# A change to a kernel

A Trainium2 kernel in raw Bass. Each change is traced through the code before it is run; then its result is given, and at the end why.

## The inputs

From the reference program:

~~~python
kernel_name = 'mk_hybrid_d1_jaxref_r4_d6ac92'
~~~

The reference program's inputs, by name, type and shape:

~~~text
L0_attn_a_x: float32 [8, 512, 256]
L0_attn_a_qk_w: float32 [256, 512]
L0_attn_a_qk_b: float32 [512]
L0_attn_a_lepe_w: float32 [3, 256, 256]
L0_attn_a_lepe_b: float32 [256]
L0_attn_b_ln1_w: float32 [256]
L0_attn_b_ln1_b: float32 [256]
L0_attn_b_ln2_w: float32 [256]
L0_attn_b_ln2_b: float32 [256]
L0_attn_b_time_decay: float32 [256]
L0_attn_b_time_first: float32 [256]
L0_attn_b_time_mix_k: float32 [1, 1, 256]
L0_attn_b_time_mix_v: float32 [1, 1, 256]
L0_attn_b_time_mix_r: float32 [1, 1, 256]
L0_attn_b_w_key: float32 [256, 256]
L0_attn_b_w_value: float32 [256, 256]
L0_attn_b_w_recept: float32 [256, 256]
L0_attn_b_w_output: float32 [256, 256]
L0_attn_b_f_time_mix_k: float32 [1, 1, 256]
L0_attn_b_f_time_mix_r: float32 [1, 1, 256]
L0_attn_b_f_w_key: float32 [256, 1024]
L0_attn_b_f_w_recept: float32 [256, 256]
L0_attn_b_f_w_value: float32 [1024, 256]
L0_ffn_gate_w: float32 [8, 256]
L0_ffn_w1: float32 [8, 256, 512]
L0_ffn_w2: float32 [8, 512, 256]
L0_ffn_w3: float32 [8, 256, 512]
~~~

## The kernel

This version passes the check below. Parts that the changes do not touch are left out, as marked.

~~~python
import concourse.bass as bass
# ... lines 2 to 7 stand in the diff
ACT = mybir.ActivationFunctionType
AXX = mybir.AxisListType.X
P = 128
B, N, C = 8, 512, 256
TB = N // P
T = B * TB
KC = C // P
HEADS, HD = 8, C // 8
LT = 3
EX, H = 8, 512
HC = H // P
TOPK = 2
NBLK = TOPK * B * N // P + EX - 1
ROWS = T * P + P
# ... lines 22 to 35 left out
def wait_count(engine, sem, value):
    if isinstance(value, int) and value <= 0:
        return
    engine.wait_ge(sem, value)
def wait_apart(engine, sem, value, passed):
    wait_count(engine, sem, value)
    engine.sem_inc(passed, 1)
class OwnSteps:
    def __init__(self, engine, sem, per_round):
        self.engine, self.sem, self.per_round = engine, sem, per_round
# ... lines 46 to 49 left out
    def link(self, ins, passed=None):
        self.k += 1
        ins.then_inc(self.sem, 1)
        self.engine.wait_ge(self.sem, self.base + self.k)
        if passed is not None:
            self.engine.sem_inc(passed, 1)
# ... lines 56 to 69 left out
def stage_constants(nc, ident, head_mask, block_mask, neg_half, tables):
    with ExitStack() as ctx:
        made = ctx.enter_context(nc.semaphore("const_made"))
        zeros = ctx.enter_context(nc.sbuf_tensor("zeros", [P, C], F32))
        cleared = ctx.enter_context(nc.semaphore("const_cleared"))
        written = ctx.enter_context(nc.semaphore("const_written"))
        block = ctx.enter_context(nc.Block())
        @block.gpsimd
        def _(pool):
            nc.gpsimd.memset(neg_half[:], -0.5).then_inc(made, 1)
            nc.gpsimd.memset(ident[:], 0.0).then_inc(made, 1)
            nc.gpsimd.memset(head_mask[:], 1.0 / N).then_inc(made, 1)
            nc.gpsimd.memset(block_mask[:], 1.0 / float(N) ** 0.5).then_inc(made, 1)
            pool.wait_ge(made, 4)
            nc.gpsimd.affine_select(out=ident[:], in_=ident[:], compare_op=ALU.not_equal, fill=1.0, base=0,
                                    pattern=[[-1, P]], channel_multiplier=1).then_inc(made, 1)
            pair = HD // 2
            nc.gpsimd.affine_select(out=head_mask[:], in_=head_mask[:], compare_op=ALU.is_ge, fill=0.0, base=0,
                                    pattern=[[-pair, HEADS]], channel_multiplier=1).then_inc(made, 1)
            bm = block_mask[:].rearrange("p (g e) -> p g e", e=HD)
            nc.gpsimd.affine_select(out=bm, in_=bm, compare_op=ALU.is_ge, fill=0.0, base=0,
                                    pattern=[[-HD, P // HD], [0, HD]], channel_multiplier=1).then_inc(made, 1)
            pool.wait_ge(made, 7)
            nc.gpsimd.affine_select(out=head_mask[:], in_=head_mask[:], compare_op=ALU.is_ge, fill=0.0,
                                    base=pair - 1, pattern=[[pair, HEADS]], channel_multiplier=-1).then_inc(made, 1)
            nc.gpsimd.affine_select(out=bm, in_=bm, compare_op=ALU.is_ge, fill=0.0, base=HD - 1,
                                    pattern=[[HD, P // HD], [0, HD]], channel_multiplier=-1).then_inc(made, 1)
            pool.wait_ge(made, 9)
        @block.vector
        def _(dve):
            nc.vector.memset(zeros[:], 0.0).then_inc(cleared, 1)
        @block.sync
        def _(sp):
            sp.wait_ge(cleared, 1)
            for table in tables:
# ... lines 105 to 120 stand in the diff
        qk_bias = sb("a_qk_bias", [P, 4])
        lepe_s = sb("a_lepe_s", [P, LT, KC, C])
        lepe_bias = sb("a_lepe_bias", [P, 1, C])
# ... lines 124 to 152 left out
        x0_in, x_in, w_in, wg_in, tab_in = sem("a_x0_in"), sem("a_x_in"), sem("a_w_in"), sem("a_wg_in"), sem("a_tab_in")
        own_dve, own_pool = sem("a_own_dve"), sem("a_own_pool")
        var_ready, rstd_ready, xn_ready = sem("a_var_ready"), sem("a_rstd_ready"), sem("a_xn_ready")
# ... lines 156 to 160 left out
        v_ready, x1_ready = sem("a_v_ready"), sem("a_x1_ready")
# ... lines 162 to 168 stand in the diff
        def round_next(b):
# ... lines 170 to 173 left out
        def _(sp):
            xv = x_dram.rearrange("b (t p) c -> p (b t) c", p=P)
            sp.dma_start(x[:, 0:TB, :], xv[:, 0:TB, :]).then_inc(x0_in, 16)
            sp.dma_start(qk_raw[:], qk_w.rearrange("(k p) n -> p k n", p=P)).then_inc(w_in, 16)
            sp.dma_start(qk_bias[:].rearrange("p (h two) -> p h two", two=2),
                         qk_b.rearrange("(h i two) -> i h two", h=2, two=2)).then_inc(w_in, 16)
            sp.dma_start(x[:, TB:2 * TB, :], xv[:, TB:2 * TB, :]).then_inc(x1_in, 16)
            sp.dma_start(lepe_s[:], lepe_w.rearrange("t (k p) n -> p t k n", p=P)).then_inc(wl_in, 16)
            sp.dma_start(x[:, 2 * TB:, :], xv[:, 2 * TB:, :]).then_inc(x_in, 16)
            def store(b, par):
                sp.wait_ge(x1_ready, 2 * b + 2)
                sp.dma_start(token_rows(x_dram_out, b), sequence_tiles(x, b)).then_inc(x_stored, 16)
                sp.wait_ge(xg_ready, b + 1)
                sp.dma_start(token_rows(normed_dram, b), xg[:]).then_inc(xg_stored, 16)
            over_batches(sp, store)
            sp.wait_ge(x_stored, 16 * B)
            sp.wait_ge(xg_stored, 16 * B)
        @block.scalar
        def _(act):
# ... lines 193 to 214 left out
            act.wait_ge(w_in, 32)
# ... lines 216 to 232 left out
        def _(pool):
            own = OwnSteps(pool, own_pool, 4)
            def rstd(mvt, ready, done):
                own.link(nc.gpsimd.tensor_scalar(mvt[:, :, 1], mvt[:, :, 1], EPS, None, ALU.add))
                nc.gpsimd.tensor_tensor(mvt[:, :, 1], mvt[:, :, 1], neg_half[:, 0:TB], ALU.pow).then_inc(done, 1)
# ... lines 238 to 241 left out
            pool.wait_ge(var_ready, 1)
            rstd(mv, var_ready, rstd_ready)
            pool.wait_ge(tab_in, 48)
            pool.wait_ge(xn_ready, 1)
            add_bias(0)
            own.pad()
# ... lines 248 to 257 stand in the diff
                nc.gpsimd.tensor_tensor(qA[:], el[:, 0:2, :], cos_s[:].to_broadcast([P, 2, N]), ALU.mult)
                nc.gpsimd.tensor_tensor(qB[:, 0, :], el[:, 1, :], nsin_s[:], ALU.mult)
# ... lines 260 to 269 stand in the diff
            over_batches(pool, period)
            own.round(B + 1)
            pool.wait_ge(var2_ready, B)
            rstd(mv2, var2_ready, rstd2_ready)
        @block.vector
        def _(dve):
            own = OwnSteps(dve, own_dve, 8)
# ... lines 277 to 283 stand in the diff
            def normalise(dst, mvt, b, done):
# ... lines 285 to 287 left out
                last.then_inc(done, 1)
# ... lines 289 to 294 left out
            dve.wait_ge(w_in, 32)
# ... lines 296 to 362 left out
        def _(pe):
# ... lines 364 to 391 left out
            def period(b, par):
# ... lines 393 to 411 left out
                if not is_last(b):
                    pe.wait_ge(xn_ready, b + 2)
# ... lines 414 to 441 left out
                        last.then_inc(attn_done, 1)
# ... lines 443 to 449 stand in the diff
            return ctx.enter_context(nc.sbuf_tensor(name, shape, dt))
        def sem(name):
            return ctx.enter_context(nc.semaphore(name))
        top = sb(tag + "r_top", [P, T, 8])
# ... lines 454 to 460 stand in the diff
        rz = sb(tag + "r_rz", [P, T])
# ... lines 462 to 466 left out
        before = sb(tag + "r_before", [P, P])
# ... lines 468 to 472 left out
        endp = sb(tag + "r_endp", [P, EX])
        base = sb(tag + "r_base", [P, EX, 1])
        place = sb(tag + "r_place", [P, EX, T])
# ... lines 476 to 482 stand in the diff
        blk = sb(tag + "r_blk", [P, 2, TOPK, T])
        lane = sb(tag + "r_lane", [P, P])
# ... lines 485 to 491 stand in the diff
        spare = sb(tag + "r_spare", [P, BLOCKS])
# ... lines 493 to 502 stand in the diff
                           allow_small_or_imprecise_dtypes=True).then_inc(made, 1)
            nc.gpsimd.iota(row0[:], pattern=[[P, BLOCKS], [0, EX]], base=0, channel_multiplier=0,
# ... lines 505 to 508 left out
            nc.gpsimd.memset(before[:], 1.0).then_inc(made, 1)
# ... lines 510 to 518 left out
                           allow_small_or_imprecise_dtypes=True).then_inc(made, 1)
# ... lines 520 to 525 stand in the diff
                    pool.wait_ge(sent_used, g - 1)
                ids = token[:, g * CH:(g + 1) * CH].unsqueeze(2).to_broadcast([P, CH, BLOCKS])
# ... lines 528 to 538 stand in the diff
            pe.wait_ge(both_ready, 1)
            m = both[:].rearrange("p e t -> p (e t)")
            nc.tensor.matmul(bank[0][:, 0:EX * T], before[:], m, start=True, stop=True)
            nc.tensor.matmul(bank[1][:, 0:EX * T], ones[:], m, start=True, stop=True).then_inc(count_done, 1)
            out = bank[2][:, 0:2 * BLOCKS]
            for g in range(T // CH):
                pe.wait_ge(row_hot_ready, g + 1)
                pe.wait_ge(scores_sent, g + 1)
                pe.wait_ge(tokens_sent, g + 1)
                for k in range(TOPK):
                    for j in range(CH):
                        first, final = g == k == j == 0, g == T // CH - 1 and k == TOPK - 1 and j == CH - 1
                        last = nc.tensor.matmul(out, row_hot[g % 2][:, k, j, :],
                                                sent[g % 2][:, k, j, :, :].rearrange("p a b -> p (a b)"),
                                                start=first, stop=final)
                last.then_inc(sent_used, 1)
        @block.vector
        def _(dve):
# ... lines 557 to 560 left out
            for t in range(T):
                last = nc.vector.max_index(topi[:, t, :], top[:, t, :], logits[:, t, :])
            nc.vector.tensor_tensor(d2[:], top[:, :, 1], top[:, :, 0], ALU.subtract)
# ... lines 564 to 569 stand in the diff
                last = nc.vector.tensor_tensor(hot[:, k, :, :], idx[:, k:k + 1, :].to_broadcast([P, EX, T]),
# ... lines 571 to 587 stand in the diff
            own.link(nc.vector.tensor_tensor(place[:], incl[:], tot[:], ALU.subtract))
            own.link(nc.vector.tensor_tensor(place[:], place[:], base[:].to_broadcast([P, EX, T]), ALU.add))
            own.link(nc.vector.tensor_tensor(place[:], place[:], bank[0][:, 0:EX * T].rearrange("p (e t) -> p e t", t=T),
                                             ALU.add))
            own.link(nc.vector.tensor_tensor(prod[:], hot[:], place[:].unsqueeze(1).to_broadcast([P, TOPK, EX, T]), ALU.mult))
            own.link(nc.vector.tensor_reduce(posf[:], prod[:].rearrange("p k e t -> p k t e"), AXX, ALU.add))
            own.link(nc.vector.tensor_copy(posi[:, 0], posf[:]))
# ... lines 595 to 605 stand in the diff
                for k in range(TOPK):
                    last = nc.vector.tensor_tensor(
                        block_hot[g % 2][:, k], blk[:, 0, k, tiles].unsqueeze(2).to_broadcast([P, CH, BLOCKS]),
# ... lines 609 to 621 left out
            dve.wait_ge(sent_used, T // CH)
# ... lines 623 to 626 left out
def over_blocks(engine, body):
# ... lines 628 to 630 left out
    with engine.Fori(3, NBLK - 3, 2) as i:
        body(i, 1)
# ... lines 633 to 667 stand in the diff
            return ctx.enter_context(nc.sbuf_tensor(name, shape, dt))
# ... lines 669 to 675 stand in the diff
        y = [sb(tag + f"m_y{i}", [P, C]) for i in range(2)]
        gather_token = [sb(tag + f"m_gather_token{i}", [P, 1], U32) for i in range(2)]
# ... lines 678 to 684 stand in the diff
                                                         sem(tag + "m_xT_ready"), sem(tag + "m_y_evac"))
        block = ctx.enter_context(nc.Block())
        def column(t, i):
            return t[:, bass.ds(i, 1)] if not isinstance(i, int) else t[:, i:i + 1]
        @block.gpsimd
        def _(pool):
# ... lines 691 to 705 stand in the diff
            gather(0, 0)
# ... lines 707 to 717 left out
            pool.wait_ge(added, 16 * NBLK)
        @block.scalar
        def _(act):
            def evacuate_h(i, par):
                act.wait_ge(th_done, i + 1)
                wait_count(act, y_done, i - 1)
                nc.scalar.activation(hT[par][:].rearrange("p k t -> p (k t)"), th_bank[par][:], ACT.Copy).then_inc(th_evac, 1)
            def step(i, par):
                act.wait_ge(a_done, i + 1)
                wait_count(act, h_ready, i - 1)
                nc.scalar.activation(g[par][:], a_bank[par][:], ACT.Silu).then_inc(silu_done, 1)
                if not is_first(i):
                    evacuate_h(i - 1, 1 - par)
            over_blocks(act, step)
            evacuate_h(NBLK - 1, 0)
        @block.vector
        def _(dve):
# ... lines 735 to 741 stand in the diff
                    dve.wait_ge(added, 16 * (i - 1))
                nc.vector.tensor_scalar(y[par][:], y_bank[:, 0:C], column(row_score, i), None, ALU.mult).then_inc(y_evac, 1)
            evacuate_x(0, 0)
            def step(i, par):
                dve.wait_ge(silu_done, i + 1)
                dve.wait_ge(b_done, i + 1)
                wait_count(dve, th_done, i - 1)
                nc.vector.tensor_tensor(h[par][:], g[par][:], b_bank[par][:], ALU.mult).then_inc(h_ready, 1)
# ... lines 750 to 756 left out
        def _(pe):
            def transpose_x(i, par):
                pe.wait_ge(loaded[par], 8 * (i - par) + 16)
                wait_count(pe, xT_ready, i)
# ... lines 761 to 763 left out
            def expert_of(i):
                return pe.value_load(block_expert[0:1, bass.ds(i, 1)] if not isinstance(i, int) else block_expert[0:1, i:i + 1],
# ... lines 766 to 775 stand in the diff
                wait_count(pe, th_evac, i - 1)
                for k in range(HC):
                    last = nc.tensor.transpose(th_bank[par][:, k * P:(k + 1) * P], h[par][:, k * P:(k + 1) * P], ident[:])
                last.then_inc(th_done, 1)
            def down(i, par, e):
                pe.wait_ge(th_evac, i + 1)
                wait_count(pe, y_evac, i)
                for k in range(HC):
                    last = nc.tensor.matmul(y_bank[:, 0:C], hT[par][:, k, :], weights(w2_s, e)[:, k * C:(k + 1) * C],
# ... lines 785 to 801 stand in the diff
                    down(i - 1, 1 - par, expert_of(i - 1))
            over_blocks(pe, step)
            transpose_h(NBLK - 1, 0)
# ... lines 805 to 811 stand in the diff
            return ctx.enter_context(nc.sbuf_tensor("b_" + name, shape, dt))
        def sem(name):
            return ctx.enter_context(nc.semaphore("b_" + name))
# ... lines 815 to 829 left out
        al, be = sb("al", [P, KC, N + 1]), sb("be", [P, KC, N + 1])
# ... lines 831 to 834 left out
        xg, xgT = sb("xg", [P, TB, C]), sb("xgT", [P, KC, N])
        w_in, v_in, prep = sem("w_in"), sem("v_in"), sem("prep")
# ... lines 837 to 845 stand in the diff
        kvr_done, kvr_evac, s_ready, d2_ready, expd = sem("kvr_done"), sem("kvr_evac"), sem("s_ready"), sem("d2_ready"), sem("expd")
        dv_ready, ev_ready, sg_ready, g_ready = sem("dv_ready"), sem("ev_ready"), sem("sg_ready"), sem("g_ready")
        wo_done, xb_ready, xn2_ready, mix2_ready = sem("wo_done"), sem("xb_ready"), sem("xn2_ready"), sem("mix2_ready")
        fk_done, h_relu, h_ready, fr_done = sem("fk_done"), sem("h_relu"), sem("h_ready"), sem("fr_done")
        fs_ready, fs2_ready, vk_done, sum_ready, x3_ready, xg_ready = (sem("fs_ready"), sem("fs2_ready"), sem("vk_done"),
                                                                       sem("sum_ready"), sem("x3_ready"), sem("xg_ready"))
        block = ctx.enter_context(nc.Block())
# ... lines 853 to 873 left out
        def _(sp):
            def load_x(b):
                sp.dma_start(sequence_tiles(x, b), token_rows(x_from, b)).then_inc(x_in[min(b, 2)], 16)
            load_x(0)
            load_x(1)
            for dst, src in ((wk_s, w_key), (wv_s, w_value), (wr_s, w_recept), (wo_s, w_output), (wf_s, f_w_recept),
                             (fk_s, f_w_key), (fv_s, f_w_value)):
                sp.dma_start(dst[:], src.rearrange("(k p) n -> p k n", p=P)).then_inc(w_in, 16)
            for i in range(KC):
                sp.dma_start(gate_s[:, i, :], gate_w[:, i * P:(i + 1) * P].rearrange("e p -> p e"),
                             allow_slow_non_contiguous=True).then_inc(w_in, 16)
            for b in range(2, B):
                load_x(b)
            def store(b):
                sp.wait_ge(x3_ready, b + 1)
                sp.dma_start(token_rows(x_to, b), sequence_tiles(x, b)).then_inc(x_stored, 16)
                sp.wait_ge(xg_ready, b + 1)
                sp.dma_start(token_rows(normed_dram, b), xg[:]).then_inc(xg_stored, 16)
            over_periods(sp, store)
            sp.wait_ge(x_stored, 16 * B)
            sp.wait_ge(xg_stored, 16 * B)
        @block.scalar
        def _(act):
# ... lines 897 to 922 left out
            def exponential(b, step):
# ... lines 924 to 935 left out
                elif step == 4:
                    nc.scalar.activation(e2[:], e2[:], ACT.Exp, scale=-1.0).then_inc(expd, 1)
                else:
                    act.wait_ge(expd, 6 * b + 4)
                    nc.scalar.activation(e1[:], e1[:], ACT.Exp, scale=-1.0).then_inc(expd, 1)
            def hidden(b):
# ... lines 942 to 953 left out
                for h in range(2):
                    act.wait_ge(fr_done, 2 * b + h + 1)
                    nc.scalar.activation(fs[:, h, :], xb_[4 + h][:], ACT.Tanh, scale=0.5).then_inc(fs_ready, 1)
            def gate_part(b):
# ... lines 958 to 963 left out
                nc.scalar.activation(sequence_tiles(logits, b - 1),
                                     tbk[0][:, 0:TB * EX].rearrange("p (t e) -> p t e", e=EX),
                                     ACT.Copy).then_inc(t_emptied, 1)
            def carry(b):
# ... lines 968 to 974 stand in the diff
                last.then_inc(a_ready, 1)
# ... lines 976 to 998 left out
# ... lines 999 to 1005 stand in the diff
            def norm_begun(b, value):
                rstd(mv, var_ready, rstd_ready, b + 1, value)
            def norm_begun1(b, value):
# ... lines 1009 to 1018 stand in the diff
                nc.gpsimd.tensor_tensor(dv[:], d2[:], v[:], ALU.mult).then_inc(dv_ready, 1)
            def entering_value(b):
# ... lines 1021 to 1033 stand in the diff
            norm_begun1(0, 2)
# ... lines 1035 to 1041 left out
            def period(b):
                done = 4 if static(b, 0) else 4 * b + 3
                if static(b, B - 1):
                    done = 4 * (B - 2) + 3 + 2
                rstd(mv2, var2_ready, rstd2_ready, b + 1, done + 1)
                if not static(b, 0):
                    rstd(mvg, varg_ready, rstdg_ready, b, done + 2)
                    done = done + 1
# ... lines 1050 to 1057 left out
                if has_next(b, 2):
                    norm_begun1(b + 2, done + 3)
# ... lines 1060 to 1069 stand in the diff
            rstd(mvg, varg_ready, rstdg_ready, B, 4 * (B - 2) + 3 + 4 + 1)
        @block.vector
        def _(dve):
            f, m_, e_, r_, w_, g_ = (OwnSteps(dve, sm, n) for sm, n in ((own_f, 3), (own_m, 1), (eps_ready, 1), (own_r, 3),
                                                                        (own_w, 1), (own_g, 1)))
            m2 = OwnSteps(dve, sem("own_m2"), 1)
# ... lines 1076 to 1082 stand in the diff
            def normalise(dst, src, mvt):
# ... lines 1084 to 1097 left out
            def begin_xn(b):
                dve.wait_ge(rstd1_ready, b + 1)
                normalise(xn, lambda j: a[:, j, :], lambda j: mv1[:, j, :]).then_inc(xn_ready, 1)
            def mixes(own, src, outs, b, done):
                own.round(b)
                own.link(nc.vector.tensor_tensor(dT[:], src[:, :, 1:N + 1], src[:, :, 0:N], ALU.subtract))
                for dst, m in outs:
# ... lines 1105 to 1107 left out
                    last.then_inc(done, 1)
# ... lines 1109 to 1112 left out
            def exponent_scan(b):
                dve.wait_ge(kvr_evac, 6 * b + 2)
# ... lines 1115 to 1231 left out
        def _(pe):
# ... lines 1233 to 1281 left out
            def period(b):
# ... lines 1283 to 1297 left out
                if has_next(b, 1):
                    pe.wait_ge(kvr_evac, 6 * b + 12)
                else:
                    pe.wait_ge(xb_ready, 2 * b + 2)
                    pe.wait_ge(sum_ready, b)
# ... lines 1303 to 1310 left out
                wait_count(pe, fs_ready, 2 * b)
# ... lines 1312 to 1315 left out
                if has_next(b, 2):
                    pe.wait_ge(xn_ready, b + 3)
# ... lines 1318 to 1321 left out
def build(nc, x_in, qk_w, qk_b, lepe_w, lepe_b, ln1_w, ln1_b, ln2_w, ln2_b, time_decay, time_first, mix_k, mix_v, mix_r,
          w_key, w_value, w_recept, w_output, f_mix_k, f_mix_r, f_w_key, f_w_recept, f_w_value, gate_w, w1, w2, w3,
          cos_t, sin_t, out):
    x_mid = nc.dram_tensor("x_rows", (ROWS, C), F32, kind="Internal").ap()
    normed = nc.dram_tensor("normed_rows", (ROWS, C), F32, kind="Internal").ap()
    with ExitStack() as ctx:
        def sb(name, shape, dt=F32):
            return ctx.enter_context(nc.sbuf_tensor(name, shape, dt))
        logits = sb("logits", [P, T, EX])
        ident = sb("ident", [P, P])
        head_mask = sb("head_mask", [P, HEADS])
# ... lines 1333 to 1346 stand in the diff
        "L0_attn_b_w_key", "L0_attn_b_w_value", "L0_attn_b_w_recept", "L0_attn_b_w_output", "L0_attn_b_f_time_mix_k",
        "L0_attn_b_f_time_mix_r", "L0_attn_b_f_w_key", "L0_attn_b_f_w_recept", "L0_attn_b_f_w_value",
        "L0_ffn_gate_w", "L0_ffn_w1", "L0_ffn_w2", "L0_ffn_w3"]
def kernel(**inputs):
# ... lines 1351 to 1359 left out
    for name, a in [(n, inputs[n]) for n in _INS] + [("rope_cos", _np.cos(angles)), ("rope_sin", _np.sin(angles))]:
        a = _np.ascontiguousarray(a)
        arrays[f"in_{name}"] = a
        args.append(nc.dram_tensor(f"in_{name}", a.shape, _mybir.dt.from_np(a.dtype), kind="ExternalInput").ap())
    args.append(nc.dram_tensor("out_x", (ROWS, C), F32, kind="ExternalOutput").ap())
# ... lines 1365 to 1367 left out
~~~

## The check

Each version is built for the chip and then run in the instruction-level simulator with its race detector on. The run must end, and the outputs must be finite and agree with the reference within bounds. A version can fail by a data race, a semaphore race, a deadlock, NaN or inf, wrong values, a read of memory that it has not written, or a refusal by the build. The simulator fills memory that was never written with NaN and refuses most reads of bytes that still belong to an earlier tile. The race detector takes semaphore waits and drains, with what follows from them, as order. Queue order serves between TensorE's matmuls and transposes, except in the row-tile case below; on another engine it does not order a compute instruction's write after an earlier compute instruction's read, whatever the distance. It also counts as data races, when nothing orders them, two engines on one PSUM bank and 32-partition quadrant, reads included; two matmuls from different row tiles of one tiling mode into one bank and quadrant; and two Pool instructions in which different Q7 cores both read or both write the same 16 partitions, the cores being counted from each operand's start partition. A wait on an engine's compute instruction covers its earlier compute instructions. Most reads of SBUF or PSUM bytes last written under another tensor's name are refused, padding included.

## Change 1, to the kernel above

~~~diff
--- before.py
+++ after.py
@@ -2,6 +2,7 @@
 from concourse import mybir
 from contextlib import ExitStack
 F32 = mybir.dt.float32
+F32R = mybir.dt.float32r
 I32 = mybir.dt.int32
 U32 = mybir.dt.uint32
 ALU = mybir.AluOpType
@@ -105,16 +106,18 @@
                 sp.dma_start(table[T * P:ROWS, :], zeros[:]).then_inc(written, 16)
             sp.wait_ge(written, 16 * len(tables))
 def phase_attention(nc, x_dram, qk_w, qk_b, lepe_w, lepe_b, gate_w, cos_t, sin_t,
-                    normed_dram, x_dram_out, logits, ident, head_mask, block_mask, neg_half, bank):
+                    normed_dram, x_dram_out, logits, ident, head_mask, block_mask, neg_half, bank, passed):
     tb0, tb1, q0, q1, q2, q3, l0, l1 = bank
     q, tbk, lb = [q0, q1, q2, q3], [tb0, tb1], [l0, l1]
     ORDER = (2, 3, 0, 1)
     proj = {2: q0, 3: q1, 0: q2, 1: q3}
+    sems = []
     with ExitStack() as ctx:
         def sb(name, shape, dt=F32):
             return ctx.enter_context(nc.sbuf_tensor(name, shape, dt))
         def sem(name):
-            return ctx.enter_context(nc.semaphore(name))
+            sems.append(nc.alloc_semaphore(name))
+            return sems[-1]
         x = sb("a_x", [P, T, C])
         qk_raw = sb("a_qk_raw", [P, KC, 2 * C])
         qk_s = sb("a_qk_s", [P, KC, 4, P])
@@ -162,7 +165,6 @@
         var2_ready, rstd2_ready, xg_ready = sem("a_var2_ready"), sem("a_rstd2_ready"), sem("a_xg_ready")
         w_ready = sem("a_w_ready")
         x_stored, xg_stored = sem("a_x_stored"), sem("a_xg_stored")
-        passed_dve, passed_pool = sem("a_passed_dve"), sem("a_passed_pool")
         block = ctx.enter_context(nc.Block())
         def round_gate(b):
             return 4 * b - 1 if not (isinstance(b, int) and b == B) else 4 * B - 2
@@ -248,10 +250,10 @@
             def period(b, par):
                 own.round(b + 1)
                 if not is_last(b):
-                    wait_apart(pool, var_ready, b + 2, passed_pool)
+                    wait_apart(pool, var_ready, b + 2, passed["pool"])
                     rstd(mv, var_ready, rstd_ready)
                 if not is_first(b):
-                    wait_apart(pool, var2_ready, b, passed_pool)
+                    wait_apart(pool, var2_ready, b, passed["pool"])
                     rstd(mv2, var2_ready, rstd2_ready)
                 pool.wait_ge(q_ready, b + 1)
                 wait_count(pool, attn_done, 2 * b)
@@ -260,10 +262,10 @@
                 own.link(nc.gpsimd.tensor_tensor(qB[:, 1, :], el[:, 0, :], sin_s[:], ALU.mult))
                 nc.gpsimd.tensor_tensor(qr[:], qA[:], qB[:], ALU.add).then_inc(qr_ready, 1)
                 if not is_last(b):
-                    wait_apart(pool, xn_ready, b + 2, passed_pool)
+                    wait_apart(pool, xn_ready, b + 2, passed["pool"])
                     add_bias(b + 1)
                 for h in range(2):
-                    wait_apart(pool, v_ready, 2 * b + h + 1, passed_pool)
+                    wait_apart(pool, v_ready, 2 * b + h + 1, passed["pool"])
                     xt = x[:, bass.ds(b * TB + 2 * h, 2), :] if not isinstance(b, int) else x[:, b * TB + 2 * h:b * TB + 2 * h + 2, :]
                     nc.gpsimd.tensor_tensor(xt, xt, v[:, h, :, :], ALU.add).then_inc(x1_ready, 1)
                 own.pad()
@@ -277,7 +279,7 @@
             def statistics(bnt, mvt, b, done):
                 for j in range(TB):
                     last = nc.vector.bn_stats(bnt[:, j, :], tile_of(x, b, j))
-                own.link(last, passed_dve)
+                own.link(last, passed["dve"])
                 for j in range(TB):
                     last = nc.vector.bn_aggr(mvt[:, j, :], bnt[:, j, :])
                 last.then_inc(done, 1)
@@ -443,7 +445,10 @@
             over_batches(pe, period)
             gate_transposes(B)
             gate_products(B)
-def phase_route(nc, tag, logits, row_token, row_score, block_expert, bank):
+    nc.clear_and_free_semaphores(sems)
+    nc.all_engine_barrier()
+def phase_route(nc, tag, logits, row_token, row_score, block_expert, weights, bank, passed):
+    w1, w2, w3, up_hi, up_lo, w2_s, w2_in = weights
     BLOCKS = NBLK
     with ExitStack() as ctx:
         def sb(name, shape, dt=F32):
@@ -454,7 +459,6 @@
         topi = sb(tag + "r_topi", [P, T, 8], U32)
         idx = sb(tag + "r_idx", [P, TOPK, T])
         diff = sb(tag + "r_diff", [P, T, EX])
-        prob = sb(tag + "r_prob", [P, T, EX])
         d2 = sb(tag + "r_d2", [P, T])
         p2 = sb(tag + "r_p2", [P, T])
         tot_p = sb(tag + "r_tot_p", [P, T])
@@ -476,7 +480,6 @@
         prod = sb(tag + "r_prod", [P, TOPK, EX, T])
         posf = sb(tag + "r_posf", [P, TOPK, T])
         row0 = sb(tag + "r_row0", [1, BLOCKS, EX])
-        past = sb(tag + "r_past", [1, BLOCKS, EX])
         ebf = sb(tag + "r_ebf", [1, BLOCKS])
         score = sb(tag + "r_score", [P, TOPK, T])
         posi = sb(tag + "r_posi", [P, 2, TOPK, T], I32)
@@ -485,7 +488,7 @@
         blocks = sb(tag + "r_blocks", [P, BLOCKS])
         lane_of = sb(tag + "r_lane_of", [P, 1])
         token = sb(tag + "r_token", [P, T])
-        CH = 4
+        CH = 2
         row_hot = [sb(tag + f"r_row_hot{i}", [P, TOPK, CH, P]) for i in range(2)]
         block_hot = [sb(tag + f"r_block_hot{i}", [P, TOPK, CH, BLOCKS]) for i in range(2)]
         sent = [sb(tag + f"r_sent{i}", [P, TOPK, CH, 2, BLOCKS]) for i in range(2)]
@@ -493,10 +496,35 @@
         own_dve, made, top_ready, exp_done, both_ready, count_done, pos_ready = (
             sem(tag + "r_own_dve"), sem(tag + "r_made"), sem(tag + "r_top_ready"), sem(tag + "r_exp_done"), sem(tag + "r_both_ready"),
             sem(tag + "r_count_done"), sem(tag + "r_pos_ready"))
+        RAW = 4
+        raw = sb(tag + "r_raw", [P, RAW, H])
+        raw_in = [sem(tag + f"r_raw_in{i}") for i in range(RAW)]
+        hi_ready, lo_pool, lo_dve = sem(tag + "r_hi_ready"), sem(tag + "r_lo_pool"), sem(tag + "r_lo_dve")
         row_hot_ready, block_hot_ready, scores_sent, tokens_sent, sent_used = (
             sem(tag + "r_row_hot_ready"), sem(tag + "r_block_hot_ready"), sem(tag + "r_scores_sent"),
             sem(tag + "r_tokens_sent"), sem(tag + "r_sent_used"))
         block = ctx.enter_context(nc.Block())
+        CHUNKS = EX * 2 * KC
+        DVE_TURN = 3
+        def dve_lows(c):
+            return (c + DVE_TURN - 1) // DVE_TURN
+        def low_part(engine, c, done):
+            engine.wait_ge(hi_ready, c + 1)
+            e, n, k = c // (2 * KC), c // KC % 2, c % KC
+            part = slice(k * H, (k + 1) * H)
+            engine.tensor_tensor(up_lo[n][:, e, part], raw[:, c % RAW, :], up_hi[n][:, e, part].bitcast(F32),
+                                 ALU.subtract).then_inc(done, 1)
+        @block.sync
+        def _(sp):
+            for c in range(CHUNKS):
+                if c >= RAW:
+                    before = c - RAW + 1
+                    if dve_lows(before):
+                        sp.wait_ge(lo_dve, dve_lows(before))
+                    if before - dve_lows(before):
+                        sp.wait_ge(lo_pool, before - dve_lows(before))
+                e, n, k = c // (2 * KC), c // KC % 2, c % KC
+                sp.dma_start(raw[:, c % RAW, :], (w1, w3)[n][e, k * P:(k + 1) * P, :]).then_inc(raw_in[c % RAW], 16)
         @block.gpsimd
         def _(pool):
             nc.gpsimd.iota(expert_id[:], pattern=[[1, EX], [0, T]], base=0, channel_multiplier=0,
@@ -520,6 +548,10 @@
             nc.gpsimd.iota(token[:], pattern=[[P, T]], base=-T * P, channel_multiplier=1,
                            allow_small_or_imprecise_dtypes=True).then_inc(made, 1)
             pool.wait_ge(made, 12)
+            lows = [c for c in range(CHUNKS) if c % DVE_TURN]
+            early = len(lows) - T // CH // 2
+            for c in lows[:early]:
+                low_part(nc.gpsimd, c, lo_pool)
             for g in range(T // CH):
                 pool.wait_ge(block_hot_ready, g + 1)
                 if g >= 2:
@@ -528,11 +560,24 @@
                 for k in range(TOPK):
                     last = nc.gpsimd.tensor_tensor(sent[g % 2][:, k, :, 0, :], block_hot[g % 2][:, k, :, :], ids, ALU.mult)
                 last.then_inc(tokens_sent, 1)
+                if g % 2:
+                    low_part(nc.gpsimd, lows[early + g // 2], lo_pool)
         @block.scalar
         def _(act):
+            for e in range(EX):
+                act.dma_start(w2_s[:, e, :].rearrange("p (k c) -> p k c", c=C),
+                              w2[e].rearrange("(k p) c -> p k c", p=P)).then_inc(w2_in, 16)
+            def high_part(c):
+                act.wait_ge(raw_in[c % RAW], 16 * (c // RAW + 1))
+                e, n, k = c // (2 * KC), c // KC % 2, c % KC
+                nc.scalar.activation(up_hi[n][:, e, k * H:(k + 1) * H], raw[:, c % RAW, :], ACT.Copy).then_inc(hi_ready, 1)
+            for c in range(RAW):
+                high_part(c)
             act.wait_ge(top_ready, 1)
-            nc.scalar.activation(prob[:], diff[:], ACT.Exp)
+            nc.scalar.activation(diff[:], diff[:], ACT.Exp)
             nc.scalar.activation(p2[:], d2[:], ACT.Exp).then_inc(exp_done, 1)
+            for c in range(RAW, CHUNKS):
+                high_part(c)
         @block.tensor
         def _(pe):
             pe.wait_ge(made, 8)
@@ -564,6 +609,7 @@
             nc.vector.tensor_tensor(diff[:], logits[:], top[:, :, 0:1].to_broadcast([P, T, EX]),
                                     ALU.subtract).then_inc(top_ready, 1)
             dve.wait_ge(top_ready, 1)
+            low_part(nc.vector, 0, lo_dve)
             own.link(nc.vector.tensor_copy(idx[:], topi[:, :, 0:TOPK].rearrange("p t k -> p k t")))
             dve.wait_ge(made, 8)
             for k in range(TOPK):
@@ -571,17 +617,20 @@
                                                expert_id[:], ALU.is_equal)
             own.link(last)
             nc.vector.tensor_tensor(both[:], hot[:, 0, :, :], hot[:, 1, :, :], ALU.add).then_inc(both_ready, 1)
+            low_part(nc.vector, DVE_TURN, lo_dve)
             dve.wait_ge(exp_done, 1)
-            own.link(nc.vector.tensor_reduce(tot_p[:], prob[:], AXX, ALU.add))
+            own.link(nc.vector.tensor_reduce(tot_p[:], diff[:], AXX, ALU.add))
             own.link(nc.vector.reciprocal(rz[:], tot_p[:]))
             nc.vector.tensor_copy(score[:, 0, :], rz[:])
             nc.vector.tensor_tensor(score[:, 1, :], p2[:], rz[:], ALU.mult)
+            low_part(nc.vector, 2 * DVE_TURN, lo_dve)
             dve.wait_ge(count_done, 1)
             own.link(nc.vector.tensor_copy(tot[:].rearrange("p e t -> p (e t)"), bank[1][:, 0:EX * T]))
             own.link(nc.vector.tensor_tensor_scan(incl[:].rearrange("p e t -> p (e t)"), keep[:],
                                                   tot[:].rearrange("p e t -> p (e t)"), 0.0, ALU.mult, ALU.add))
             own.link(nc.vector.tensor_scalar(counti[:], incl[:, :, T - 1], float(P - 1), None, ALU.add))
             own.link(nc.vector.tensor_scalar(counti[:], counti[:], 7, 7, ALU.arith_shift_right, ALU.logical_shift_left))
+            low_part(nc.vector, 3 * DVE_TURN, lo_dve)
             own.link(nc.vector.tensor_copy(padded[:], counti[:]))
             own.link(nc.vector.tensor_tensor_scan(endp[:], ones_e[:], padded[:], 0.0, ALU.mult, ALU.add))
             nc.vector.tensor_tensor(base[:, :, 0], endp[:], padded[:], ALU.subtract)
@@ -595,11 +644,15 @@
             own.link(nc.vector.tensor_scalar(posi[:, 1], posi[:, 0], P - 1, None, ALU.bitwise_and))
             own.link(nc.vector.tensor_scalar(posi[:, 0], posi[:, 0], 7, None, ALU.arith_shift_right))
             own.link(nc.vector.tensor_copy(blk[:], posi[:]))
-            own.link(nc.vector.tensor_tensor(past[:], row0[:], endp[0:1, :].unsqueeze(1).to_broadcast([1, BLOCKS, EX]), ALU.is_ge))
-            own.link(nc.vector.tensor_reduce(ebf[:], past[:], AXX, ALU.add))
+            low_part(nc.vector, 4 * DVE_TURN, lo_dve)
+            own.link(nc.vector.tensor_tensor(row0[:], row0[:], endp[0:1, :].unsqueeze(1).to_broadcast([1, BLOCKS, EX]), ALU.is_ge))
+            own.link(nc.vector.tensor_reduce(ebf[:], row0[:], AXX, ALU.add))
             own.link(nc.vector.tensor_scalar(block_expert[:], ebf[:], float(EX - 1), None, ALU.min))
             dve.wait_ge(made, 12)
+            late = range(5 * DVE_TURN, CHUNKS, DVE_TURN)
             for g in range(T // CH):
+                if g % 2 and g // 2 < len(late):
+                    low_part(nc.vector, late[g // 2], lo_dve)
                 if g >= 2:
                     dve.wait_ge(sent_used, g - 1)
                 tiles = slice(g * CH, (g + 1) * CH)
@@ -633,35 +686,20 @@
         body(i + 1, 0)
     for i in range(NBLK - 2, NBLK):
         body(i, i % 2)
-def phase_experts(nc, tag, normed_dram, x_dram, w1, w2, w3, logits, ident, bank):
+def phase_experts(nc, tag, normed_dram, x_dram, w1, w2, w3, logits, ident, bank, passed):
     with ExitStack() as ctx:
         def sb(name, shape, dt=F32):
             return ctx.enter_context(nc.sbuf_tensor(tag + name, shape, dt))
-        w1_s, w3_s, w2_s = (sb("w1", [P, EX, KC * H]), sb("w3", [P, EX, KC * H]), sb("w2", [P, EX, HC * C]))
+        up_hi = [sb(f"up_hi{n}", [P, EX, KC * H], F32R) for n in range(2)]
+        up_lo = [sb(f"up_lo{n}", [P, EX, KC * H], F32R) for n in range(2)]
+        w2_s = sb("w2", [P, EX, HC * C])
         row_token = sb("row_token", [P, NBLK], U32)
         row_score = sb("row_score", [P, NBLK])
         block_expert = sb("block_expert", [1, NBLK], I32)
-        w_in = [ctx.enter_context(nc.semaphore(tag + f"w{n}_in")) for n in (1, 2, 3)]
-        load_weights(nc, w1, w2, w3, w1_s, w2_s, w3_s, w_in)
-        phase_route(nc, tag, logits, row_token, row_score, block_expert, bank)
-        phase_blocks(nc, tag, normed_dram, x_dram, w1_s, w2_s, w3_s, w_in, row_token, row_score, block_expert, ident, bank)
-def load_weights(nc, w1, w2, w3, w1_s, w2_s, w3_s, w_in):
-    block = nc.Block()
-    with block:
-        @block.sync
-        def _(sp):
-            for e in range(EX):
-                sp.dma_start(w1_s[:, e, :].rearrange("p (k h) -> p k h", h=H),
-                             w1[e].rearrange("(k p) h -> p k h", p=P)).then_inc(w_in[0], 16)
-            for e in range(EX):
-                sp.dma_start(w2_s[:, e, :].rearrange("p (k c) -> p k c", c=C),
-                             w2[e].rearrange("(k p) c -> p k c", p=P)).then_inc(w_in[1], 16)
-        @block.scalar
-        def _(act):
-            for e in range(EX):
-                act.dma_start(w3_s[:, e, :].rearrange("p (k h) -> p k h", h=H),
-                              w3[e].rearrange("(k p) h -> p k h", p=P)).then_inc(w_in[2], 16)
-def phase_blocks(nc, tag, normed_dram, x_dram, w1_s, w2_s, w3_s, w_in, row_token, row_score, block_expert, ident, bank):
+        w2_in = ctx.enter_context(nc.semaphore(tag + "w2_in"))
+        phase_route(nc, tag, logits, row_token, row_score, block_expert, (w1, w2, w3, up_hi, up_lo, w2_s, w2_in), bank, passed)
+        phase_blocks(nc, tag, normed_dram, x_dram, up_hi, up_lo, w2_s, w2_in, row_token, row_score, block_expert, ident, bank, passed)
+def phase_blocks(nc, tag, normed_dram, x_dram, up_hi, up_lo, w2_s, w2_in, row_token, row_score, block_expert, ident, bank, passed):
     a_bank, b_bank, th_bank, xt_bank, y_bank = bank[0:2], bank[2:4], bank[4:6], bank[6], bank[7]
     with ExitStack() as ctx:
         def sb(name, shape, dt=F32):
@@ -669,7 +707,8 @@
         def sem(name):
             return ctx.enter_context(nc.semaphore(name))
         xs = [sb(tag + f"m_xs{i}", [P, C]) for i in range(2)]
-        xT = [sb(tag + f"m_xT{i}", [P, KC, P]) for i in range(2)]
+        xT_hi = [sb(tag + f"m_xT_hi{i}", [P, KC * P], F32R) for i in range(2)]
+        xT_lo = [sb(tag + f"m_xT_lo{i}", [P, KC * P], F32R) for i in range(2)]
         g = [sb(tag + f"m_g{i}", [P, H]) for i in range(2)]
         h = [sb(tag + f"m_h{i}", [P, H]) for i in range(2)]
         hT = [sb(tag + f"m_hT{i}", [P, HC, P]) for i in range(2)]
@@ -678,7 +717,8 @@
         add_token = [sb(tag + f"m_add_token{i}", [P, 1], U32) for i in range(2)]
         loaded = [sem(tag + f"m_loaded{i}") for i in range(2)]
         added = sem(tag + "m_added")
-        own_pool, passed_pool = sem(tag + "m_own_pool"), sem(tag + "m_passed_pool")
+        own_pool = sem(tag + "m_own_pool")
+        hi_ready = sem(tag + "m_hi_ready")
         a_done, b_done, th_done, xt_done, y_done = (sem(tag + "m_a_done"), sem(tag + "m_b_done"), sem(tag + "m_th_done"),
                                                     sem(tag + "m_xt_done"), sem(tag + "m_y_done"))
         silu_done, th_evac, h_ready, xT_ready, y_evac = (sem(tag + "m_silu_done"), sem(tag + "m_th_evac"), sem(tag + "m_h_ready"),
@@ -691,15 +731,15 @@
             own = OwnSteps(pool, own_pool, 2)
             def gather(i, par):
                 wait_count(pool, xt_done, i - 1)
-                own.link(nc.gpsimd.tensor_copy(gather_token[par][:], column(row_token, i)), passed_pool)
+                own.link(nc.gpsimd.tensor_copy(gather_token[par][:], column(row_token, i)), passed["pool"])
                 nc.gpsimd.indirect_dma_start(xs[par][:], None, normed_dram[:],
                                              bass.IndirectOffsetOnAxis(ap=gather_token[par][:], axis=0)
                                              ).then_inc(loaded[par], 16)
             def add(i, par):
                 pool.wait_ge(y_evac, i + 1)
-                own.link(nc.gpsimd.tensor_copy(add_token[par][:], column(row_token, i)), passed_pool)
+                own.link(nc.gpsimd.tensor_copy(add_token[par][:], column(row_token, i)), passed["pool"])
                 if not is_first(i):
-                    wait_apart(pool, added, 16 * i, passed_pool)
+                    wait_apart(pool, added, 16 * i, passed["pool"])
                 nc.gpsimd.indirect_dma_start(x_dram[:], bass.IndirectOffsetOnAxis(ap=add_token[par][:], axis=0),
                                              y[par][:], None, compute_op=ALU.add).then_inc(added, 16)
             own.round(0)
@@ -735,7 +775,9 @@
             def evacuate_x(i, par):
                 dve.wait_ge(xt_done, i + 1)
                 wait_count(dve, b_done, i - 1)
-                nc.vector.tensor_copy(xT[par][:].rearrange("p k t -> p (k t)"), xt_bank[:, 0:C]).then_inc(xT_ready, 1)
+                nc.vector.tensor_copy(xT_hi[par][:], xt_bank[:, 0:C]).then_inc(hi_ready, 1)
+                dve.wait_ge(hi_ready, i + 1)
+                nc.vector.tensor_tensor(xT_lo[par][:], xt_bank[:, 0:C], xT_hi[par][:].bitcast(F32), ALU.subtract).then_inc(xT_ready, 1)
             def evacuate_y(i, par):
                 dve.wait_ge(y_done, i + 1)
                 if not (isinstance(i, int) and i < 2):
@@ -766,10 +808,13 @@
                                      min_val=0, max_val=EX - 1)
             def weights(w, e):
                 return w[:, bass.ds(e, 1), :].rearrange("p a n -> p (a n)")
-            def up(w, e, par, out, done):
+            def up(n, e, par, out, done):
                 for k in range(KC):
-                    last = nc.tensor.matmul(out[:], xT[par][:, k, :], weights(w, e)[:, k * H:(k + 1) * H],
-                                            start=(k == 0), stop=(k == KC - 1))
+                    hi, lo = (t[par][:, k * P:(k + 1) * P] for t in (xT_hi, xT_lo))
+                    w_hi, w_lo = (weights(w[n], e)[:, k * H:(k + 1) * H] for w in (up_hi, up_lo))
+                    nc.tensor.matmul(out[:], hi, w_hi, start=(k == 0), stop=False)
+                    nc.tensor.matmul(out[:], hi, w_lo, start=False, stop=False)
+                    last = nc.tensor.matmul(out[:], lo, w_hi, start=False, stop=(k == KC - 1))
                 last.then_inc(done, 1)
             def transpose_h(i, par):
                 pe.wait_ge(h_ready, i + 1)
@@ -785,17 +830,16 @@
                                             start=(k == 0), stop=(k == HC - 1))
                 last.then_inc(y_done, 1)
             transpose_x(0, 0)
-            for weight_in in w_in:
-                pe.wait_ge(weight_in, 16 * EX)
+            pe.wait_ge(w2_in, 16 * EX)
             def step(i, par):
                 e = expert_of(i)
                 pe.wait_ge(xT_ready, i + 1)
                 wait_count(pe, silu_done, i - 1)
-                up(w1_s, e, par, a_bank[par], a_done)
+                up(0, e, par, a_bank[par], a_done)
                 if not is_first(i):
                     transpose_h(i - 1, 1 - par)
                 wait_count(pe, h_ready, i - 1)
-                up(w3_s, e, par, b_bank[par], b_done)
+                up(1, e, par, b_bank[par], b_done)
                 if not (isinstance(i, int) and i == NBLK - 1):
                     transpose_x(i + 1, 1 - par)
                 if not is_first(i):
@@ -805,7 +849,7 @@
             down(NBLK - 1, 0, expert_of(NBLK - 1))
 def phase_mix(nc, ln1_w, ln1_b, ln2_w, ln2_b, time_decay, time_first, mix_k, mix_v, mix_r, w_key, w_value, w_recept,
               w_output, f_mix_k, f_mix_r, f_w_key, f_w_recept, f_w_value, gate_w,
-              x_from, normed_dram, x_to, logits, ident, neg_half, bank):
+              x_from, normed_dram, x_to, logits, ident, neg_half, bank, passed):
     tbk, xb_ = bank[0:2], bank[2:8]
     with ExitStack() as ctx:
         def sb(name, shape, dt=F32):
@@ -837,9 +881,9 @@
         x_in = [sem(f"x_in{i}") for i in range(3)]
         x_stored, xg_stored = sem("x_stored"), sem("xg_stored")
         own_f, own_m, own_r, own_w, own_g = (sem(f"own_{n}") for n in "fmrwg")
-        eps_ready, a_ready, xb_added, passed_act = sem("eps_ready"), sem("a_ready"), sem("xb_added"), sem("passed_act")
+        eps_ready, a_ready, xb_added = sem("eps_ready"), sem("a_ready"), sem("xb_added")
         num_scaled, num_summed, num_ready = sem("num_scaled"), sem("num_summed"), sem("num_ready")
-        own_pool, passed_dve, passed_pool = sem("own_pool"), sem("passed_dve"), sem("passed_pool")
+        own_pool = sem("own_pool")
         var_ready, rstd_ready, var1_ready, rstd1_ready = sem("var_ready"), sem("rstd_ready"), sem("var1_ready"), sem("rstd1_ready")
         var2_ready, rstd2_ready, varg_ready, rstdg_ready = sem("var2_ready"), sem("rstd2_ready"), sem("varg_ready"), sem("rstdg_ready")
         xn_ready, t_filled, t_emptied, mix_ready = sem("xn_ready"), sem("t_filled"), sem("t_emptied"), sem("mix_ready")
@@ -968,7 +1012,7 @@
                 wait_count(act, xb_added, b)
                 wait_count(act, xn2_ready, b)
                 act.wait_ge(xn_ready, b + 1)
-                act.sem_inc(passed_act, 1)
+                act.sem_inc(passed["act"], 1)
                 for j in range(TB):
                     stat = tile_of(mv_all, b, j)
                     last = nc.scalar.activation(xb[:, j, :], tile_of(x, b, j), ACT.Identity, bias=stat[:, 0:1], scale=stat[:, 1:2])
@@ -999,7 +1043,7 @@
         @block.gpsimd
         def _(pool):
             def rstd(mvt, ready, done, count, value):
-                wait_apart(pool, ready, count, passed_pool)
+                wait_apart(pool, ready, count, passed["pool"])
                 nc.gpsimd.tensor_scalar(mvt[:, :, 1], mvt[:, :, 1], EPS, None, ALU.add).then_inc(own_pool, 1)
                 pool.wait_ge(own_pool, value)
                 nc.gpsimd.tensor_tensor(mvt[:, :, 1], mvt[:, :, 1], neg_half[:, 0:TB], ALU.pow).then_inc(done, 1)
@@ -1009,10 +1053,10 @@
                 rstd(mv1, var1_ready, rstd1_ready, b + 1, value)
             def gate_scaled(b):
                 wait_count(pool, g_ready, b)
-                wait_apart(pool, kvr_evac, 6 * b + 6, passed_pool)
+                wait_apart(pool, kvr_evac, 6 * b + 6, passed["pool"])
                 nc.gpsimd.tensor_scalar(sg[:], sg[:], 0.5, 0.5, ALU.mult, ALU.add).then_inc(sg_ready, 1)
             def entering_exponent(b):
-                wait_apart(pool, eps_ready, b + 1, passed_pool)
+                wait_apart(pool, eps_ready, b + 1, passed["pool"])
                 nc.gpsimd.tensor_tensor(d2[:], k[:], eps[:, :, 1:N + 1], ALU.subtract).then_inc(d2_ready, 1)
             def decayed_value(b):
                 pool.wait_ge(expd, 6 * b + 1)
@@ -1021,13 +1065,13 @@
                 pool.wait_ge(expd, 6 * b + 5)
                 nc.gpsimd.tensor_tensor(ev[:], e2[:], v[:], ALU.mult).then_inc(ev_ready, 1)
             def numerator(b):
-                wait_apart(pool, num_scaled, b + 1, passed_pool)
-                wait_apart(pool, ev_ready, b + 1, passed_pool)
+                wait_apart(pool, num_scaled, b + 1, passed["pool"])
+                wait_apart(pool, ev_ready, b + 1, passed["pool"])
                 nc.gpsimd.tensor_tensor(dv[:], dv[:], ev[:], ALU.add).then_inc(num_summed, 1)
-                wait_apart(pool, num_summed, b + 1, passed_pool)
+                wait_apart(pool, num_summed, b + 1, passed["pool"])
                 nc.gpsimd.tensor_tensor(dv[:], dv[:], sg[:], ALU.mult).then_inc(num_ready, 1)
             def add_mixed(b):
-                wait_apart(pool, xb_ready, 2 * b + 2, passed_pool)
+                wait_apart(pool, xb_ready, 2 * b + 2, passed["pool"])
                 xt = sequence_tiles(x, b)
                 nc.gpsimd.tensor_tensor(xt, xt, xb[:], ALU.add).then_inc(xb_added, 1)
             norm_begun(0, 1)
@@ -1060,10 +1104,10 @@
                 if has_next(b, 1):
                     entering_value(b + 1)
                     numerator(b + 1)
-                wait_apart(pool, fs_ready, 2 * b + 2, passed_pool)
+                wait_apart(pool, fs_ready, 2 * b + 2, passed["pool"])
                 nc.gpsimd.tensor_scalar(fs[:], fs[:], 0.5, 0.5, ALU.mult, ALU.add).then_inc(fs2_ready, 1)
                 wait_count(pool, xb_added, b + 1)
-                wait_apart(pool, sum_ready, b + 1, passed_pool)
+                wait_apart(pool, sum_ready, b + 1, passed["pool"])
                 xt = sequence_tiles(x, b)
                 nc.gpsimd.tensor_tensor(xt, xt, fs[:].rearrange("p h (t c) -> p (h t) c", c=C), ALU.add).then_inc(x3_ready, 1)
             over_periods(pool, period)
@@ -1076,7 +1120,7 @@
             def statistics(src, bnt, mvt, own, done):
                 for j in range(TB):
                     last = nc.vector.bn_stats(bnt[:, j, :], src(j))
-                own.link(last, passed_dve)
+                own.link(last, passed["dve"])
                 for j in range(TB):
                     last = nc.vector.bn_aggr(mvt[:, j, :], bnt[:, j, :])
                 last.then_inc(done, 1)
@@ -1333,14 +1377,15 @@
         block_mask = sb("block_mask", [P, P])
         neg_half = sb("neg_half", [P, TB])
         bank = [ctx.enter_context(nc.psum_tensor(f"bank{i}", [P, N], F32)) for i in range(8)]
+        passed = {engine: ctx.enter_context(nc.semaphore("passed_" + engine)) for engine in ("dve", "pool", "act")}
         stage_constants(nc, ident, head_mask, block_mask, neg_half, (x_mid, normed, out))
         phase_attention(nc, x_in, qk_w, qk_b, lepe_w, lepe_b, gate_w, cos_t, sin_t, normed, x_mid, logits, ident,
-                        head_mask, block_mask, neg_half, bank)
-        phase_experts(nc, "first_", normed, x_mid, w1, w2, w3, logits, ident, bank)
+                        head_mask, block_mask, neg_half, bank, passed)
+        phase_experts(nc, "first_", normed, x_mid, w1, w2, w3, logits, ident, bank, passed)
         phase_mix(nc, ln1_w, ln1_b, ln2_w, ln2_b, time_decay, time_first, mix_k, mix_v, mix_r, w_key, w_value, w_recept,
                   w_output, f_mix_k, f_mix_r, f_w_key, f_w_recept, f_w_value, gate_w, x_mid, normed, out, logits, ident,
-                  neg_half, bank)
-        phase_experts(nc, "second_", normed, out, w1, w2, w3, logits, ident, bank)
+                  neg_half, bank, passed)
+        phase_experts(nc, "second_", normed, out, w1, w2, w3, logits, ident, bank, passed)
 _INS = ["L0_attn_a_x", "L0_attn_a_qk_w", "L0_attn_a_qk_b", "L0_attn_a_lepe_w", "L0_attn_a_lepe_b",
         "L0_attn_b_ln1_w", "L0_attn_b_ln1_b", "L0_attn_b_ln2_w", "L0_attn_b_ln2_b", "L0_attn_b_time_decay",
         "L0_attn_b_time_first", "L0_attn_b_time_mix_k", "L0_attn_b_time_mix_v", "L0_attn_b_time_mix_r",
~~~

### Trace

1. Hunks in order.
- `F32R` is added. `phase_attention` takes `passed`, allocates its semaphores through `nc.alloc_semaphore`, then clears and frees them after the `with`, followed by a barrier.
- Route: `prob` and `past` go, with `diff` and `row0` used in place. `CH` goes 4→2. `raw` (4 slots), `raw_in[0..3]`, `hi_ready`, `lo_pool` and `lo_dve` are new. SP loads, ACT makes high parts, and Pool and DVE make low parts. ACT loads `w2_s`.
- Experts: `up_hi`/`up_lo` in F32R replace `w1_s`/`w3_s`. `load_weights` and its `w_in` waits are removed.
- Blocks: `xT_hi`/`xT_lo`, `m_hi_ready`, and three matmuls per k in `up`.
- Mix and build: one shared `passed` dictionary of three semaphores.

2. Constants: T=32, KC=2, NBLK=71, CHUNKS=8·2·2=32, T//CH=16. DVE takes chunks 0,3,...,30, which is 11. Pool takes the other 21: 1,2,4,5,...,28,29,31. `early` = 21−8 = 13, so Pool does 1..19 first, then one at each odd g: 20,22,23,25,26,28,29,31. That is eight odd g and eight remaining. DVE does 0,3,6,9,12 explicitly, and `late` holds 15,18,21,24,27,30 at g=1,3,5,7,9,11. Every chunk is converted once.

3. Does the SBUF total fit? Outer tensors: logits 1024, ident 512, head_mask 32, block_mask 512, neg_half 16 = 2096. Experts: 4·32768 + 32768 + 3·284 = 164692. Printed route tensors: top/topi/idx/diff and four [P,T] 3840; before, endp, base, place 1600; prod 2048, posf 256, row0 2272, ebf 284, score 256, posi and blk 1024, lane 512, blocks 284, lane_of 4, token 128, spare 284; row_hot 4096, block_hot 2272, sent 4544; raw 8192. These sum to 31896. The running total is 198684. Declarations of `hot`, `both`, `expert_id`, `keep`, `tot`, `incl`, `ones`, `counti`, `padded` and `ones_e` are left out. Their uses imply about 2048+5·1024+512+96 = 7776, giving 206460 against about 208 KiB (the Trainium skill's SBUF page). It fits by about 6 KiB. In the blocks phase the buffers are near 20 KiB, which is smaller.

4. Is a `raw` slot overwritten while it is being read? SP for c waits `lo_dve >= ceil((c-3)/3)` and `lo_pool` for the rest, so chunks 0..c−4 are finished. For c=4, before=1: `lo_dve>=1`, no Pool wait. For c=19, before=16: DVE 6 (through 15), Pool 10. For c=31, before=28: DVE 10 (through 27), Pool 18 (through 26). Each low part waited `hi_ready >= c+1`, so ACT's read is covered too. The local `before` in SP's function does not touch the tensor `before` used by PE.

5. Could two DMAs share a semaphore in flight, which the skill's DMA page warns about? `raw_in[c % RAW]` gets DMA c+4 only after the low part of c. That follows ACT's wait of 16·(c//4+1). One is in flight per semaphore. `w2_in` is shared by eight DMAs, but PE waits the full total, 16·8.

6. Does the ring deadlock? ACT makes 0..3 before `top_ready`. DVE's chunk 0 needs hi 1, and chunk 3 before `exp_done` needs hi 4; both are made ahead of ACT's wait. Chunk 6 needs DMA 6, hence chunks 0..2. Chunk 9 needs 0..5 and chunk 12 needs 0..8, all reachable.

7. The tight place is Pool's early chunk 19. DMA 19 needs chunk 15, and DVE makes it only at g=1. DVE reaches g=1 after g=0, without `sent_used` (g<2) and after `made` 12, which Pool issued before its early lows. Chunk 15 needs chunks 0..11, Pool's first eight. So DVE reaches 15 while Pool is parked, Pool finishes 19, and `tokens_sent` starts. DVE's g=2 wait for `sent_used>=1` is then met. The rest of the DVE group body is left out.

8. Later groups. Pool g=1 chunk 20 needs 0..16. Pool g=3 chunk 22 needs DVE's 18, placed at g=3 ahead of its `sent_used` wait. DVE g=7 chunk 24 needs Pool's 20, from g=1. DVE g=11 chunk 30 needs Pool's 26 at Pool g=9; that needs `block_hot_ready` 10, already given. Pool g=15 chunk 31 needs DVE's 27, from g=9. No cycle.

9. In-place softmax: DVE writes `diff`, ACT waits `top_ready`, overwrites it with Exp, and DVE reduces after `exp_done`. That increment is on the next ACT instruction, and a wait covers earlier ones. `row0` is rewritten under `own.link`, with the reduce after it. Pool wrote it second among the printed iotas, inside `made` 8.

10. Operand legality: ACT Copy writes F32R from SBUF. Pool's subtract touches SBUF only. DVE's new subtract has one PSUM input (`xt_bank`) and one SBUF input, within the PSUM page's limit of one. Both matmul operands are F32R; 512 columns is one bank.

11. `evacuate_x` reads the bank twice. `xT_hi` is written with `hi_ready`, DVE waits i+1, then the subtract increments `xT_ready`. PE's next transpose waits `xT_ready >= i`, now carried by the second read, so `xt_bank` is not overwritten early. For block i, `xT_hi[par]` is rewritten after `b_done >= i-1`, the final matmuls of block i−2. That chain passes through `xT_ready`, so DVE's own earlier read is ordered as well. At i=0,1 there is no old reader; at i=2, `b_done>=1`; at i=70, 69.

12. Accumulation: start only on the first product at k=0; the other five add hi·lo, lo·hi and k=1 terms. Only lo·lo is dropped, so the values stay close to fp32. `up_lo = raw - hi` uses the rounded bytes through bitcast under the same tensor name.

13. Removed waits: w1/w3 were guarded by `w_in`. Now the last Pool low part (31) has no wait on `lo_pool` by anyone before PE reads it in the next Block. Does the Block boundary order it? ACT's `up_hi` writes are all followed by lows. The Block's end orders `up_lo` if it drains each engine; its body is not printed, and the Trainium skill does not say. `block_expert`, written by DVE and read by PE across the same boundary, has own-engine waits, so it does not prove this. This is the one residual doubt.

14. Attention's semaphores are cleared after the Block exits and before `all_engine_barrier`, so no later phase can increment a reused number before the clear. Its own final waits precede the Block's end, the same boundary as step 13. Each shared `passed` entry is incremented by one engine and never waited upon, so no wait can be met by a wrong increment.

15. Weighing: the ring, the space sum and the double evacuation close. The riskiest access is PE's read of `up_lo` after chunk 31, closed by the Block boundary; within the ring it is DMA 19, closed by DVE's `late[0]` at g=1. The forecast is a pass.

Verdict before the run: it passes the check (chance of passing: 79 in 100).

### Result

The version passed the check.

## Why change 1 passed

A near version failed with a semaphore race:

~~~text
SemaphoreRace: SP (I-1460) increments semaphore 114:first_r_raw_in0 from 0 to 16 but is not ordered after Pool (I-1456), which cleared it: on hardware the increment may land before that and be discarded.
~~~

From that version to this one:

~~~diff
--- before.py
+++ after.py
@@ -447,4 +447,5 @@
             gate_products(B)
     nc.clear_and_free_semaphores(sems)
+    nc.all_engine_barrier()
 def phase_route(nc, tag, logits, row_token, row_score, block_expert, weights, bank, passed):
     w1, w2, w3, up_hi, up_lo, w2_s, w2_in = weights
~~~

The version holds at the hand-over of semaphore numbers from attention to routing. Attention now takes its semaphores through `nc.alloc_semaphore` and returns them with `nc.clear_and_free_semaphores(sems)`, so `phase_route` may be given the same numbers.

The new SP block begins with `sp.dma_start(raw[:, c % RAW, :], ...).then_inc(raw_in[c % RAW], 16)`. For c=0 to 3 it has no wait before it, because the waits start at `if c >= RAW`.

The near version lacked only `nc.all_engine_barrier()`. Its message names Pool (I-1456) as the clearer and SP (I-1460) as raising `first_r_raw_in0` from 0 to 16 with nothing ordering the two. The increment could land before the clear and be discarded. ACT's `act.wait_ge(raw_in[c % RAW], 16 * (c // RAW + 1))` would then have nothing to meet it; that stall is not run.

The barrier makes SP wait until Pool has passed its clear. The deciding rule comes from the message: an increment must be ordered after the clear of its semaphore. The big picture page of the Trainium skill supports it, since engines run in parallel and meet only through semaphores. The chip itself is not run.

The trace in hindsight. The forecast was right. Step 14 decided it: the clear comes before `all_engine_barrier`, so no later phase can increment a reused number first. It does not name the exposed increment, SP's unwaited DMA into `raw_in[0]`, and step 15 ranks `up_lo` and DMA 19 as riskier.

The recount agrees: 11 DVE and 21 Pool chunks, 13 of them early, 31896 printed route bytes, and about 6,300 bytes spare.

Step 3 guessed the 7776 bytes of left-out tensors; the build's acceptance settles the fit. Step 7 left part of the DVE group unseen. Step 13 rested on the unprinted Block exit; for the checker, the pass settles that doubt about chunk 31, as it does the ring's progress.

To carry over. When a phase clears and frees semaphores whose numbers a later phase may reuse, check that every engine's first increment there is ordered after the clearing engine, above all a DMA issued with no wait before it.
